# A change to a kernel

A Trainium2 kernel in raw Bass. Each change is traced through the code before it is run; then its result is given, and at the end why.

## The inputs

From the reference program:

~~~python
kernel_name = 'mk_conv_seq_d2_conv_nchw96_r4_490bd8'
~~~

The reference program's inputs, by name, type and shape:

~~~text
x: float32 [4, 24, 64, 64]
L0_conv_rpb_table: float32 [225, 3]
L0_conv_qkv_w: float32 [72, 24]
L0_conv_qkv_b: float32 [72]
L0_conv_proj_w: float32 [24, 24]
L0_conv_proj_b: float32 [24]
L0_conv_norm1_g: float32 [24]
L0_conv_norm1_b: float32 [24]
L0_conv_norm2_g: float32 [24]
L0_conv_norm2_b: float32 [24]
L0_conv_pin_w: float32 [126, 24]
L0_conv_dw_w: float32 [126, 1, 3, 3]
L0_conv_pout_w: float32 [24, 63]
L1_conv_w1: float32 [24, 24]
L1_conv_b1: float32 [24]
L1_conv_g1: float32 [24]
L1_conv_be1: float32 [24]
L1_conv_m1: float32 [24]
L1_conv_v1: float32 [24]
L1_conv_wg: float32 [48, 48]
L1_conv_bg: float32 [48]
L1_conv_gg: float32 [48]
L1_conv_beg: float32 [48]
L1_conv_mg: float32 [48]
L1_conv_vg: float32 [48]
L1_conv_w2: float32 [24, 48]
L1_conv_b2: float32 [24]
L1_conv_g2: float32 [24]
L1_conv_be2: float32 [24]
L1_conv_m2: float32 [24]
L1_conv_v2: float32 [24]
L1_conv_wf1: float32 [96, 24]
L1_conv_bf1: float32 [96]
L1_conv_wf2: float32 [24, 96]
L1_conv_bf2: float32 [24]
~~~

## The kernel

This version passes the check below. Parts that the changes do not touch are left out, as marked.

~~~python
from contextlib import ExitStack
import concourse.bass as bass
from concourse import mybir
F32 = mybir.dt.float32
F32R = mybir.dt.float32r
ALU = mybir.AluOpType
ACT = mybir.ActivationFunctionType
AX = mybir.AxisListType
B, C, H, W = 4, 24, 64, 64
NT = H * W
WS, SHIFT = 8, 4
NH, HD = 3, 8
HID = 63
BC = B * C
G2 = 2 * C
F4 = 4 * C
CH = 512
NCH = NT // CH
WT = WS * WS
NREG = 4
KX = BC + 1 + NREG
TOK = CH // 128
GR = TOK * B
TA, TB = 5, 4
# ... lines 25 to 34 stand in the diff
PACK_AT, _at = {}, 0
for _name, (_r, _c) in PACK.items():
# ... lines 37 to 43 stand in the diff
    scratch = nc.dram_tensor("scratch", [B, C * NT], F32, kind="Internal").ap()
    with ExitStack() as ctx:
        def sb(stack, name, shape, dt=F32):
            return stack.enter_context(nc.sbuf_tensor(name, shape, dt))
        def sem(name):
            return ctx.enter_context(nc.semaphore(name))
        psum = ctx.enter_context(nc.psum_tensor("psum", [128, 8 * 512], F32))
        def bank(n, cols=512):
            return psum[:, 512 * n:512 * n + cols]
# ... lines 53 to 60 stand in the diff
            r, c = PACK[name]
            a = PACK_AT[name]
            return pk[0:r, a + c0:a + (c if c1 is None else c1)]
        def vec(n):
            return wt("vecs", n, n + 1)
        att = ExitStack()
        xin = sb(att, "xin", [KX, NT])
        xtok = sb(att, "xtok", [128, NCH, GR * C])
        biasr = sb(att, "biasr", [128, 2, 2, NH * WT], F32R)
        posr = sb(att, "posr", [128, 128], F32R)
        cen = sb(att, "cen", [128, 2, GR, C])
        cen2 = sb(att, "cen2", [128, 2, GR, C])
        sqr = sb(att, "sqr", [128, 2, GR, C])
        sums = sb(att, "sums", [128, 2, GR])
        squares = sb(att, "squares", [128, 2, GR])
        var = sb(att, "var", [128, 2, GR])
        rstd = sb(att, "rstd", [128, 2, GR])
        power = sb(att, "power", [128, GR])
        xhat = sb(att, "xhat", [128, TOK, BC])
        gained = sb(att, "gained", [128, GR, C])
        ytok = sb(att, "ytok", [128, 2, GR, C])
        xs = sb(att, "xs", [KX, 2, CH])
        stq = sb(att, "stq", [128, 2, 2, WS, 128])
        kmv = sb(att, "kmv", [128, 2, WS, NH, WT])
        val = sb(att, "val", [128, 2, WS // 2, 2, 3, VW])
        diff = sb(att, "diff", [128, 2, 2, 2 * NH * WT])
        mx = sb(att, "mx", [128, 2, 2 * NH])
        pt = sb(att, "pt", [128, 2, 768])
        rz = sb(att, "rz", [128, 2, 12, 2])
        ot = sb(att, "ot", [128, 2, 2, 12, 16])
        mt = sb(att, "mt", [BC + 1, CH])
        x1s = sb(att, "x1s", [BC, 2, 8, W])
# ... lines 93 to 99 stand in the diff
        x2 = sb(last, "x2", [BC, NT])
        h = sb(last, "h", [BC, NT])
        hmin = sb(last, "hmin", [BC, 2, W])
        hpart = sb(last, "hpart", [BC, 2, 2, W])
        wmin = sb(last, "wmin", [BC, H, 2])
        near = sb(last, "near", [BC, 2, 8, W])
        xj = sb(last, "xj", [BC, 2, CH])
        gg = sb(last, "gg", [BC, 2, 2, CH])
        x3 = sb(last, "x3", [BC, 2, CH])
# ... lines 109 to 115 stand in the diff
        shift_made, shift_ready = sem("shift_made"), sem("shift_ready")
        sum_ready, cen_ready, sqr_ready, ssq_ready, var_ready, rstd_ready, xhat_ready, xs_turned, xs_ready = (
            sem(n) for n in ("sum_ready", "cen_ready", "sqr_ready", "ssq_ready", "var_ready", "rstd_ready",
                             "xhat_ready", "xs_turned", "xs_ready"))
        rows_ready = sem("rows_ready")
        x1_turned, sum2_ready, cen2_ready, sqr2_ready, ssq2_ready, var2_ready, rstd2_ready = (
            sem(n) for n in ("x1_turned", "sum2_ready", "cen2_ready", "sqr2_ready", "ssq2_ready", "var2_ready",
                             "rstd2_ready"))
        gained_ready, norm2_ready, y_ready = sem("gained_ready"), sem("norm2_ready"), sem("y_ready")
        y_stored = [sem(f"y_stored{par}") for par in range(2)]
        q_made, k_made, stq_ready, kmv_ready = (sem(n) for n in ("q_made", "k_made", "stq_ready", "kmv_ready"))
        v0_made, v1_made, val_ready = sem("v0_made"), sem("v1_made"), sem("val_ready")
        scores_made, max_ready, diff_ready, turned, probs_ready, mixed = (
            sem(n) for n in ("scores_made", "max_ready", "diff_ready", "turned", "probs_ready", "mixed"))
        rz_ready, ot_ready, out_turned, mt_ready, projected, x1s_ready, x1_ready = (
            sem(n) for n in ("rz_ready", "ot_ready", "out_turned", "mt_ready", "projected", "x1s_ready", "x1_ready"))
        borders, stack_in, edged = sem("borders"), [sem(f"stack_in{j}") for j in range(2)], sem("edged")
        conv_made, gelu_ready, gated_ready = sem("conv_made"), sem("gelu_ready"), sem("gated_ready")
        pout_made, x2_ready, w1_made, h_ready = sem("pout_made"), sem("x2_ready"), sem("w1_made"), sem("h_ready")
        hpart_ready, hmin_ready = sem("hpart_ready"), sem("hmin_ready")
        near_ready, xj_ready, wg_made, gg_ready = (
            sem(n) for n in ("near_ready", "xj_ready", "wg_made", "gg_ready"))
        w2_made, x3_ready, wf1_made, gf_ready, wf2_made, yo_ready = (
            sem(n) for n in ("w2_made", "x3_ready", "wf1_made", "gf_ready", "wf2_made", "yo_ready"))
        stored = [sem(f"stored{par}") for par in range(2)]
        S1, T1, S2, T2, SG, TG, BF = 0, 1, 2, 3, 4, 5, 6
        R1, R2, RG = 9, 10, 11
        def col(n, rows=BC):
            return small[0:rows, n:n + 1]
        def wait(eng, s, count):
            if isinstance(count, int) and count <= 0:
                return
            eng.wait_ge(s, count)
        def chunk(buf, n):
            return buf[:, bass.ts(n, CH)]
# ... lines 151 to 169 stand in the diff
                        sp.dma_start(dst.rearrange("(k p) c -> p k c", p=128),
                                     ytok[:, par].rearrange("p (k b) c -> p k b c", b=B)[:, k0:k0 + k, b, :])\
                            .then_inc(y_stored[par], 16)
            store_y(0, 0)
            store_y(1, 1)
            with sp.Fori(1, 3) as i:
# ... lines 176 to 194 stand in the diff
                sp.dma_start(out_rows[:, c * CH:(c + 1) * CH], yo[:, c % 2, :]).then_inc(stored[c % 2], 16)
            for par in range(2):
                sp.wait_ge(stored[par], 16 * NCH // 2)
        @block.gpsimd
        def _(pool):
            g = nc.gpsimd
            g.memset(stq[:], 0.0)
            g.memset(power[:], -0.5).then_inc(y_stored[0], 16 * B)
            g.memset(mt[:], 1.0).then_inc(y_stored[1], 16 * B)
            g.memset(val[:], 0.0).then_inc(zeroed, 1)
            pool.wait_ge(zeroed, 1)
            blocks = val[:, :, :, :, :, :].rearrange("k a t p n c -> k (a t p n) c")
            for x in range(2):
# ... lines 208 to 217 stand in the diff
            def second_norm(i, par):
                m = 2 * i + par
                pool.wait_ge(cen2_ready, m + 1)
                g.tensor_tensor(gained[:, :, :], cen2[:, par],
                                wt("gain2").unsqueeze(1).to_broadcast([128, GR, C]), ALU.mult)\
# ... lines 223 to 242 stand in the diff
                    root(0, m + 3, var_ready, rstd_ready)
                if second:
                    second_norm(i - 1, par)
                if before:
                    keep_x1(m - 1, 1 - par)
# ... lines 248 to 252 left out
            step(3, 0, first=False)
            step(3, 1, first=False)
# ... lines 255 to 257 left out
            def sub_near(c, par):
                pool.wait_ge(near_ready, 2 * (c + 1))
                wait(pool, wg_made, c - 1)
                g.tensor_tensor(xj[:, par, :], chunk(h, c), near[:, par].rearrange("p r w -> p (r w)"),
                                ALU.subtract).then_inc(xj_ready, 1)
# ... lines 263 to 268 left out
        def _(pe):
            mm = nc.tensor.matmul
            def make_qk(m, par):
                pe.wait_ge(xs_ready, m + 1)
                wait(pe, rows_ready, m + 1)
                wait(pe, x1s_ready, m - 2)
                mm(bank(6), wt("wq"), xs[:, par, :], start=True, stop=True).then_inc(q_made, 1)
                mm(bank(7), wt("wk"), xs[:, par, :], start=True, stop=True).then_inc(k_made, 1)
# ... lines 277 to 284 left out
            def turn_xhat(m):
                pe.wait_ge(xhat_ready, m + 1)
                for k in range(TOK):
                    l = nc.tensor.transpose(bank(7)[0:BC, 128 * k:128 * k + 128], xhat[:, k, :], wt("eye"))
                l.then_inc(xs_turned, 1)
# ... lines 290 to 309 left out
            def turn(t, w0):
                pe.wait_ge(diff_ready, 2 * (t + 1))
                wait(pe, probs_ready, t)
                for p in range(2):
                    for k in range(3):
                        at = 384 * p + 128 * k
# ... lines 316 to 318 left out
            def mix(m, l, par):
                t = 4 * m + l
                if l == 0:
                    pe.wait_ge(val_ready, m + 1)
# ... lines 323 to 326 left out
                for p in range(2):
                    for k in range(3):
                        at, src = VW * (6 * (l % 2) + 3 * p + k), 384 * p + 128 * k
# ... lines 330 to 339 left out
            def project(m):
                pe.wait_ge(mt_ready, m + 1)
                src = mt[:, :].rearrange("k (t j q) -> k j t q", j=2, q=WT)
                dst = bank(6)[0:BC].rearrange("k (t e q) -> k e t q", e=2, q=WT)
                for e in range(2):
                    for j in range(2):
                        at = BC * (2 * e + j)
                        l = mm(dst[:, e], wt("wproj", at, at + BC), src[:, j], start=(j == 0), stop=(j == 1))
                l.then_inc(projected, 1)
            def attend(m, par, coming=True, after=True, before=True, second=True):
                for l in range(4):
                    t = 4 * m + l
                    if after or l < 3:
                        turn(t + 1, (2 * l + 2) % WS)
                    if after or l < 2:
# ... lines 355 to 359 left out
                    if l == 0 and after:
                        make_qk(m + 1, 1 - par)
                    if l == 1 and after:
                        make_v(m + 1, 1 - par)
                    if l == 2:
                        pe.wait_ge(val_ready, m + 2 if after else m + 1)
# ... lines 366 to 369 left out
                    if l == 3:
                        if before:
                            project(m - 1)
                        if coming:
                            if second:
# ... lines 375 to 394 stand in the diff
                attend(2 * i, 0)
                attend(2 * i + 1, 1)
            attend(6, 0, coming=False)
            attend(7, 1, coming=False, after=False)
            pe.wait_ge(cen2_ready, 6)
# ... lines 400 to 404 left out
            turn_x1(7, 1)
            pe.wait_ge(folded, 1)
            pe.wait_ge(cen2_ready, 8)
            for b in range(B):
                pe.wait_ge(edged, b + 1)
# ... lines 410 to 417 stand in the diff
                for u in range(4):
                    n = 4 * i + u
                    wait(pe, x2_ready, n - 3)
                    for p in range(2):
                        l = mm(bank(u)[0:BC], wt("pout", BC * p, BC * p + BC), chunk(gated[:, p, :], n),
                               start=(p == 0), stop=(p == 1))
                    l.then_inc(pout_made, 1)
                for u in range(4):
# ... lines 426 to 428 left out
                    mm(bank(4 + u)[0:BC], wt("w1"), chunk(x2, n), start=True, stop=True).then_inc(w1_made, 1)
            pe.wait_ge(h_ready, NCH)
            def grapher_in(c, par):
                pe.wait_ge(xj_ready, c + 1)
                wait(pe, gg_ready, 2 * c)
                for p in range(2):
                    cols = (BC * p, BC * p + BC)
                    mm(bank(p)[0:BC], wt("wgh", *cols), chunk(h, c), start=True, stop=False)
                    l = mm(bank(p)[0:BC], wt("wgx", *cols), xj[:, par, :], start=False, stop=True)
# ... lines 438 to 451 left out
            def mlp_out(c, par):
                pe.wait_ge(gf_ready, c + 1)
                wait(pe, yo_ready, c)
                for f in range(3):
                    l = mm(bank(6)[0:BC], wt("wf2", BC * f, BC * f + BC), gf[:, par, f, :],
                           start=(f == 0), stop=(f == 2))
                l.then_inc(wf2_made, 1)
            for f in range(3):
                l = mm(bank(7)[:, f:f + 1], wt("wf1", 128 * f, 128 * f + 128), col(T2), start=True, stop=True)
# ... lines 461 to 472 left out
                    mlp_in(c, par)
            grapher_out(7, 1)
            mlp_out(6, 0)
            mlp_in(7, 1)
            mlp_out(7, 1)
# ... lines 478 to 487 stand in the diff
                    wait(act, ssq_ready, m)
                a(sqr[:, k], (cen2 if k else cen)[:, par], ACT.Square).then_inc(done, 1)
            def take_xs(m, par):
                act.wait_ge(xs_turned, m + 1)
                wait(act, v1_made, m - 1)
                a(xs[0:BC, par, :], bank(7)[0:BC], ACT.Identity, bias=vec(V_N1B), scale=vec(V_N1G))\
                    .then_inc(xs_ready, 1)
            def take_qk(m, par):
                act.wait_ge(q_made, m + 1)
                wait(act, scores_made, WS * (m - 1))
                for b in range(B):
                    rows = slice(32 * b, 32 * b + 32)
                    l = a(stq[rows, par, b // 2, :, 64 * (b % 2):64 * (b % 2) + 64],
                          bank(6)[rows].rearrange("p (w t) -> p w t", t=WT), ACT.Copy,
                          scale=wt("scales", 3, 4)[rows])
                l.then_inc(stq_ready, 1)
                act.wait_ge(k_made, m + 1)
                for i in range(NH):
                    base = kmv[:, par, 0, i, :]
                    dst = bass.AP(base.tensor, base.offset, [
                        base.ap[0], [2 * NH * WT, WS // 2], [NH * WT + (NH - 1 - 2 * i) * WT, 2], [1, WT]])
                    l = a(dst, bank(7).rearrange("p (w e t) -> p w e t", e=2, t=WT), ACT.Copy,
                          scale=wt("scales", i, i + 1))
                l.then_inc(kmv_ready, 1)
            def take_v(m, par):
# ... lines 513 to 521 left out
                l.then_inc(val_ready, 1)
            def take_out(m):
                act.wait_ge(out_turned, m + 1)
                wait(act, projected, m)
                a(mt[0:BC, :], bank(6)[0:BC], ACT.Copy).then_inc(mt_ready, 1)
# ... lines 527 to 530 left out
            def attend(m, par, coming=True, after=True, before=True, second=True):
                for l in range(4):
                    if after or l < 3:
                        exps(4 * m + l + 1, (l + 1) % 2)
                    if l == 0 and after:
                        take_qk(m + 1, 1 - par)
                    if l == 1:
                        if coming:
                            square(0, m + 2, par, cen_ready, sqr_ready)
                        if after:
# ... lines 541 to 543 left out
                    if l == 3:
                        if second:
                            square(1, m - 2, par, cen2_ready, sqr2_ready)
                        if coming:
# ... lines 548 to 558 stand in the diff
            with act.Fori(1, 3) as i:
                attend(2 * i, 0)
                attend(2 * i + 1, 1)
            attend(6, 0, coming=False)
            attend(7, 1, coming=False, after=False)
# ... lines 564 to 573 stand in the diff
                    n = 4 * i + u
                    act.wait_ge(w1_made, n + 1)
                    a(chunk(h, n), bank(4 + u)[0:BC], ACT.Identity, bias=col(T1), scale=col(S1)).then_inc(h_ready, 1)
            def gelu_g(c, par):
                act.wait_ge(wg_made, c + 1)
                wait(act, w2_made, c - 1)
                for p in range(2):
                    a(gg[:, par, p, :], bank(p)[0:BC], ACT.Gelu, bias=col(TG), scale=col(SG)).then_inc(gg_ready, 1)
            def gelu_f(c, par):
                act.wait_ge(wf1_made, c + 1)
                wait(act, wf2_made, c - 1)
                for f in range(3):
                    l = a(gf[:, par, f, :], bank(3 + f), ACT.Gelu, bias=small[:, BF + f:BF + f + 1])
# ... lines 587 to 600 left out
        def _(dve):
            v = nc.vector
            def centre(k, m, par):
                if k == 0:
                    src = (xtok[:, m, :] if isinstance(m, int) else xtok[:, bass.ds(m, 1), :].rearrange(
                        "p a n -> p (a n)")).rearrange("p (g c) -> p g c", c=C)
                    wait(dve, xhat_ready, m - 1)
                    wait(dve, cen_ready, m)
                    summed, done, dst = sum_ready, cen_ready, cen[:, par]
                else:
                    src = bank(7)[:, 0:TOK * BC].rearrange("p (g c) -> p g c", c=C)
                    dve.wait_ge(x1_turned, m + 1)
                    if isinstance(m, int) and m >= 5:
                        dve.wait_ge(y_ready, m - 1)
                    summed, done, dst = sum2_ready, cen2_ready, cen2[:, par]
                v.tensor_reduce(sums[:, k, :], src, AX.X, ALU.add).then_inc(summed, 1)
                dve.wait_ge(summed, m + 1)
                v.scalar_tensor_tensor(dst, sums[:, k, :].unsqueeze(2).to_broadcast([128, GR, C]), -1.0 / C, src,
                                       ALU.mult, ALU.add).then_inc(done, 1)
            def variance(k, m):
                squared_, summed, done = ((sqr_ready, ssq_ready, var_ready), (sqr2_ready, ssq2_ready, var2_ready))[k]
                dve.wait_ge(squared_, m + 1)
                v.tensor_reduce(squares[:, k, :], sqr[:, k], AX.X, ALU.add).then_inc(summed, 1)
                dve.wait_ge(summed, m + 1)
                v.tensor_scalar(var[:, k, :], squares[:, k, :], 1.0 / C, LN_EPS, ALU.mult, ALU.add).then_inc(done, 1)
            def normalise(k, m, par):
                deviation = rstd[:, k, :].unsqueeze(2).to_broadcast([128, GR, C])
                if k == 0:
                    dve.wait_ge(rstd_ready, m + 1)
                    wait(dve, xs_turned, m)
                    v.tensor_tensor(xhat[:, :, :].rearrange("p k (b c) -> p (k b) c", c=C), cen[:, par],
                                    deviation, ALU.mult).then_inc(xhat_ready, 1)
                else:
# ... lines 634 to 677 stand in the diff
                for w in (w0, w0 + 1):
                    dve.wait_ge(scores_made, WS * m + w + 1)
                    v.tensor_reduce(mx[:, w % 2, :], by_head(w), AX.X, ALU.max).then_inc(max_ready, 1)
                wait(dve, turned, 4 * m + w0 // 2 - 1)
                for w in (w0, w0 + 1):
                    dve.wait_ge(max_ready, WS * m + w + 1)
                    dst = diff[:, (w0 // 2) % 2, :, NH * WT * (w % 2):NH * WT * (w % 2 + 1)]
                    v.tensor_tensor(dst.rearrange("p i (h k) -> p i h k", k=WT),
                                    by_head(w).rearrange("p (i h) k -> p i h k", i=2),
                                    mx[:, w % 2, :].rearrange("p (i h) -> p i h", i=2).unsqueeze(3)
                                    .to_broadcast([128, 2, NH, WT]), ALU.subtract).then_inc(diff_ready, 1)
            def divide(m, half, par):
                g = 2 * m + half
                dve.wait_ge(mixed, 2 * g + 2)
                o = bank(4 + half, 12 * VW).rearrange("p (n c) -> p n c", c=VW)
                v.reciprocal(rz[:, half], o[:, :, 4 * HD:4 * HD + 2]).then_inc(rz_ready, 1)
                dve.wait_ge(rz_ready, g + 1)
                wait(dve, out_turned, m - 1)
                for j in range(2):
                    rows = slice(64 * j, 64 * j + 64)
                    l = v.tensor_tensor(ot[rows, par, half].rearrange("p n (x d) -> p n x d", d=HD),
                                        o[rows, :, 2 * HD * j:2 * HD * j + 2 * HD]
                                        .rearrange("p n (x d) -> p n x d", d=HD),
                                        rz[rows, half].unsqueeze(3).to_broadcast([64, 12, 2, HD]), ALU.mult)
                l.then_inc(ot_ready, 1)
            def residual(m, par):
                dve.wait_ge(projected, m + 1)
                if isinstance(m, int) and m >= 5:
                    dve.wait_ge(x1_ready, m - 1)
                src = bank(6)[0:BC].rearrange("p (w r s) -> p w r s", r=WS, s=WS)
                add = chunk(xin[0:BC], m).rearrange("p (w r s) -> p w r s", r=WS, s=WS)
# ... lines 709 to 715 left out
            def copy_rows(m, par):
                wait(dve, v1_made, m - 1)
                v.tensor_copy(xs[BC:KX, par, :], chunk(xin[BC:KX], m)).then_inc(rows_ready, 1)
            def attend(m, par, coming=True, after=True, before=True, second=True):
                def ahead(l):
                    if after or l < 2:
                        subtract_max(m if l < 2 else m + 1, (2 * l + 4) % WS)
                ahead(0)
                if before:
                    divide(m - 1, 1, 1 - par)
                if coming:
                    centre(0, m + 2, par)
                ahead(1)
                if coming:
                    variance(0, m + 2)
                    copy_rows(m + 2, par)
                ahead(2)
                divide(m, 0, par)
                if coming:
                    normalise(0, m + 2, par)
                if second:
                    centre(1, m - 2, par)
                ahead(3)
                if second:
# ... lines 740 to 760 stand in the diff
            residual(7, 1)
            centre(1, 7, 1)
            variance(1, 7)
# ... lines 764 to 778 stand in the diff
                    u = NCH * b + c
# ... lines 780 to 787 stand in the diff
                part = hmin if n == 0 else hpart[:, n % 2]
                v.tensor_reduce(part[:, :, :], here.rearrange("p (r q w) -> p q w r", q=2, w=W), AX.X, ALU.min)\
                    .then_inc(hpart_ready, 1)
# ... lines 791 to 797 stand in the diff
                for u in range(4):
                    n = 4 * i + u
                    dve.wait_ge(pout_made, n + 1)
                    v.tensor_tensor(chunk(x2, n), bank(u)[0:BC],
                                    x1[:, 8 * n:8 * n + 8, :].rearrange("p r w -> p (r w)"), ALU.add)\
# ... lines 803 to 806 left out
            v.tensor_tensor(small[:, BF:BF + 3], bank(7)[:, 0:3], wt("bf1"), ALU.add).then_inc(shift_ready, 1)
            def nearest(c, par):
                wait(dve, xj_ready, c - 1)
                for q in range(2):
                    wm = wmin[:, bass.ts(c, 8), :].rearrange("p (r q) x -> p q r x", q=2)[:, q]
                    v.tensor_tensor(near[:, par].rearrange("p (r q) (w x) -> p q r w x", q=2, x=2)[:, q],
                                    hmin[:, q, :].rearrange("p (w x) -> p w x", x=2).unsqueeze(1)
                                    .to_broadcast([BC, 4, W // 2, 2]),
                                    wm.unsqueeze(2).to_broadcast([BC, 4, W // 2, 2]), ALU.min)\
                        .then_inc(near_ready, 1)
            def add_shortcut(c, par):
                dve.wait_ge(w2_made, c + 1)
                wait(dve, wf1_made, c - 1)
                v.scalar_tensor_tensor(x3[:, par, :], bank(2)[0:BC], col(S2), chunk(x2, c), ALU.mult, ALU.add)\
                    .then_inc(x3_ready, 1)
            def finish(i, par):
                dve.wait_ge(wf2_made, 2 * i + par + 1)
                wait(dve, stored[par], 16 * i)
                v.tensor_scalar(yo[:, par, :], bank(6)[0:BC], vec(V_BF2), None, ALU.add).then_inc(yo_ready, 1)
# ... lines 826 to 841 left out
def lay_out(a):
    import numpy as np
    f = np.float32
    img, half = np.arange(B), np.arange(2)
    def blocks(w, rows=None, cols=None):
        o, n = w.shape
        m = np.zeros((B * n, B * o), f)
# ... lines 849 to 859 stand in the diff
    for r in range(NREG):
        feat[1 + r] = region == r
    qkv_w, qkv_b = a["L0_conv_qkv_w"], a["L0_conv_qkv_b"]
    p = {n: np.zeros(shape, f) for n, shape in PACK.items()}
    for b in range(B):
        rows = slice(C * b, C * b + C)
        p["wq"][rows, 32 * b:32 * b + C] = qkv_w[0:C].T
        p["wk"][rows, 32 * b:32 * b + C] = qkv_w[C:2 * C].T
        p["wv"][rows, rows] = qkv_w[2 * C:].T
        p["wq"][BC, 32 * b:32 * b + C] = qkv_b[0:C]
        p["wk"][BC, 32 * b:32 * b + C] = qkv_b[C:2 * C]
        p["wv"][BC, rows] = qkv_b[2 * C:]
        for r in range(NREG):
            p["wq"][BC + 1 + r, 32 * b + C + r] = 1.0
            p["wk"][BC, 32 * b + C + r] = MASKED
            p["wk"][BC + 1 + r, 32 * b + C + r] = -MASKED
            p["scales"][32 * b + C + r, :] = 1.0
        for i in range(NH):
            p["scales"][32 * b + HD * i:32 * b + HD * i + HD, i] = 1.0
        p["scales"][32 * b:32 * b + C, 3] = HD ** -0.5
        pair, j = divmod(b, 2)
        for y, (odd, i) in enumerate(place for halves in PLACES for place in halves):
            at, to = 2 * C * pair + HD * y, BC * (2 * odd + j) + C * b
            p["wproj"][at:at + HD, to:to + C] = a["L0_conv_proj_w"][:, HD * i:HD * i + HD].T
        for odd in range(2):
# ... lines 885 to 892 left out
    at = (y[:, None] - y[None, :] + WS - 1) * (2 * WS - 1) + z[:, None] - z[None, :] + WS - 1
    p["rpb"][:] = a["L0_conv_rpb_table"][at].transpose(0, 2, 1).reshape(WT, NH * WT)
    p["posi"][:] = np.tile(np.eye(WT, dtype=f), (2, 2))
# ... lines 896 to 899 left out
    for n, name in enumerate(per_channel):
        p["vecs"][:, n] = np.tile(a[name], B)
    p["gain2"][:], p["shift2"][:] = a["L0_conv_norm2_g"], a["L0_conv_norm2_b"]
    p["vecs"][:, V_BNEPS] = BN_EPS
    for n, name in enumerate(["bg", "gg", "beg", "mg", "vg"]):
        p["vecs_g"][:, n] = np.tile(a["L1_conv_" + name], 2)
    p["bf1"][:] = np.tile(a["L1_conv_bf1"], B).reshape(3, 128).T
    pin, taps = a["L0_conv_pin_w"], a["L0_conv_dw_w"].reshape(2 * HID, 9)
    for part in range(2):
        outs, src = slice(64 * part, 64 * part + HID), slice(HID * part, HID * part + HID)
# ... lines 910 to 916 left out
    for n, (first, count) in enumerate(((0, TA), (TA, TB))):
# ... lines 918 to 920 left out
    pack = np.zeros((128, PACK_W), f)
    for n, (r, c) in PACK.items():
        pack[0:r, PACK_AT[n]:PACK_AT[n] + c] = p[n]
    tokens = x.reshape(BC, NT // 128, 128).transpose(2, 1, 0).reshape(128, -1)
# ... lines 925 to 935 left out
~~~

## The check

Each version is built for the chip and then run in the instruction-level simulator with its race detector on. The run must end, and the outputs must be finite and agree with the reference within bounds. A version can fail by a data race, a semaphore race, a deadlock, NaN or inf, wrong values, a read of memory that it has not written, or a refusal by the build. The simulator fills memory that was never written with NaN and refuses most reads of bytes that still belong to an earlier tile.

## Change 1, to the kernel above

~~~diff
--- before.py
+++ after.py
@@ -25,10 +25,11 @@
 MASKED = -100.0
 LN_EPS, BN_EPS = 1e-5, 1e-5
 PACK = {
-    "wq": (KX, 128), "wk": (KX, 128), "wv": (KX, BC), "scales": (128, 4),
-    "rpb": (WT, NH * WT), "posi": (128, 128), "eye": (128, 128),
-    "wproj": (BC + 1, 4 * BC), "vecs": (BC, 15), "gain2": (128, C), "shift2": (128, C), "edge": (C * TA, 4),
-    "vecs_g": (BC, 5), "bf1": (128, 3), "pin": (C * TA, 127), "dwa": (C * TA, 127), "dwb": (C * TB, 127),
+    "eye": (128, 128), "wq": (KX, 128), "wk": (KX, 128), "wv": (KX, BC), "scales": (128, 4),
+    "vecs": (BC, 15), "vecs_g": (BC, 5),
+    "rpb": (WT, NH * WT), "posi": (128, 128),
+    "wproj": (BC + 1, 4 * BC), "gain2": (128, C), "shift2": (128, C), "edge": (C * TA, 4),
+    "bf1": (128, 3), "pin": (C * TA, 128), "dwa": (C * TA, 128), "dwb": (C * TB, 128),
     "pout": (128, 2 * BC), "w1": (BC, BC), "wgh": (BC, 2 * BC), "wgx": (BC, 2 * BC),
     "w2": (BC, 2 * BC), "wf1": (BC, B * F4), "wf2": (128, 3 * BC),
 }
@@ -37,7 +38,9 @@
     PACK_AT[_name] = _at
     _at += _c
 PACK_W = _at
+PACK_LOADS = (0, PACK_AT["rpb"], PACK_AT["wproj"], PACK_W)
 (V_N1G, V_N1B, V_B1, V_G1, V_BE1, V_M1, V_V1, V_B2, V_G2, V_BE2, V_M2, V_V2, V_BF2, V_BNEPS) = range(14)
+EARLY = (H - SHIFT - WS) * W * C // NT
 PLACES = (((0, 0), (0, 1)), ((0, 2), (1, 2)), ((1, 1), (1, 0)))
 VW = 2 * 2 * HD + 2
 def build(nc, xw, xt, feat, pack, out):
@@ -53,8 +56,8 @@
         pk = sb(ctx, "pk", [128, PACK_W])
         x1 = sb(ctx, "x1", [BC, H, W])
         small = sb(ctx, "small", [128, 16])
-        wca = sb(ctx, "wca", [C * TA, 127])
-        wcb = sb(ctx, "wcb", [C * TB, 127])
+        wca = sb(ctx, "wca", [C * TA, 128])
+        wcb = sb(ctx, "wcb", [C * TB, 128])
         sta = sb(ctx, "sta", [C * TA, 2, NT])
         stb = sb(ctx, "stb", [C * TB, 2, NT])
         def wt(name, c0=0, c1=None):
@@ -93,7 +96,7 @@
         att.close()
         late = ExitStack()
         gated = sb(late, "gated", [128, 2, NT])
-        gel = sb(late, "gel", [HID, 4, CH])
+        gel = sb(late, "gel", [64, 4, CH])
         late.close()
         last = ExitStack()
         _gated = sb(last, "gated_below", [128, 2, NT])
@@ -109,7 +112,8 @@
         gf = sb(last, "gf", [128, 2, 3, CH])
         yo = sb(last, "yo", [BC, 2, CH])
         last.close()
-        pack_in, x_in, feat_in = sem("pack_in"), sem("x_in"), sem("feat_in")
+        first_x_in, x_in, channels_in, rows_in = (sem(n) for n in ("first_x_in", "x_in", "channels_in", "rows_in"))
+        first_in, bias_in, weights_in = sem("first_in"), sem("bias_in"), sem("weights_in")
         zeroed = sem("zeroed")
         bias_high, bias_ready = sem("bias_high"), sem("bias_ready")
         roots_ready, folding, folded = sem("roots_ready"), sem("folding"), sem("folded")
@@ -151,19 +155,36 @@
         def tap_range(t):
             off = (t // 3 - 1) * W + t % 3 - 1
             return max(0, -off), max(0, off), NT - abs(off)
+        def y_count(m):
+            return 16 * B * (m // 2 + 2 + (m % 2 == 0))
+        def load_copies(queue, b, taps, c0, c1):
+            src = scratch[b].rearrange("(c n) -> c n", c=C)
+            for t in taps:
+                stack, k = (sta, t) if t < TA else (stb, t - TA)
+                d0, s0, n = tap_range(t)
+                queue.dma_start(stack[C * k + c0:C * k + c1, b % 2, d0:d0 + n], src[c0:c1, s0:s0 + n])\
+                    .then_inc(stack_in[b % 2], 16)
+        def stack_count(b):
+            return 16 * (TA + TB) * (b // 2 + 1 + (b % 2 == 0))
         block = ctx.enter_context(nc.Block())
         @block.sync
         def _(sp):
-            sp.dma_start(xtok[:, :, :].rearrange("p m n -> p (m n)"), xt).then_inc(x_in, 16)
-            sp.dma_start(pk[:, :], pack).then_inc(pack_in, 16)
-            sp.dma_start(xin[BC:KX, :], feat).then_inc(feat_in, 16)
-            sp.dma_start(xin[0:BC, :], xw).then_inc(feat_in, 16)
+            tokens = xtok[:, :, :].rearrange("p m n -> p (m n)")
+            two = 2 * GR * C
+            p0, p1, p2, p3 = PACK_LOADS
+            sp.dma_start(tokens[:, 0:two], xt[:, 0:two]).then_inc(first_x_in, 16)
+            sp.dma_start(pk[:, p0:p1], pack[:, p0:p1]).then_inc(first_in, 16)
+            sp.dma_start(xin[BC:KX, :], feat).then_inc(rows_in, 16)
+            sp.dma_start(pk[:, p1:p2], pack[:, p1:p2]).then_inc(bias_in, 16)
+            sp.dma_start(tokens[:, two:], xt[:, two:]).then_inc(x_in, 16)
+            sp.dma_start(pk[:, p2:p3], pack[:, p2:p3]).then_inc(weights_in, 16)
+            sp.dma_start(xin[0:BC, :], xw).then_inc(channels_in, 16)
             def store_y(m, par):
                 sp.wait_ge(y_ready, m + 1)
-                at = (8 * m + SHIFT) * W
+                at = (8 * m - SHIFT) * W
                 parts = [(0, TOK, at)]
-                if isinstance(m, int) and m == NCH - 1:
-                    parts = [(0, TOK // 2, at), (TOK // 2, TOK // 2, 0)]
+                if isinstance(m, int) and m == 0:
+                    parts = [(0, TOK // 2, NT + at), (TOK // 2, TOK // 2, 0)]
                 for k0, k, token in parts:
                     for b in range(B):
                         dst = scratch[b].rearrange("(t c) -> t c", c=C)[bass.ds(token, 128 * k), :]
@@ -176,19 +197,17 @@
                 store_y(2 * i, 0)
                 store_y(2 * i + 1, 1)
             store_y(6, 0)
+            sp.wait_ge(borders, 1)
+            sp.wait_ge(y_stored[0], y_count(6))
+            sp.wait_ge(y_stored[1], y_count(5))
+            load_copies(sp, 0, range(TA + TB), 0, EARLY)
             store_y(7, 1)
-            sp.wait_ge(borders, 1)
-            sp.wait_ge(y_stored[0], 16 * B * 5)
-            sp.wait_ge(y_stored[1], 16 * B * 6)
-            for b in range(B):
+            sp.wait_ge(y_stored[1], y_count(7))
+            load_copies(sp, 0, range(TA), EARLY, C)
+            for b in range(1, B):
                 if b >= 2:
                     sp.wait_ge(conv_made, NCH * (b - 1))
-                src = scratch[b].rearrange("(c n) -> c n", c=C)
-                for t in range(TA + TB):
-                    stack, k = (sta, t) if t < TA else (stb, t - TA)
-                    d0, s0, n = tap_range(t)
-                    sp.dma_start(stack[C * k:C * k + C, b % 2, d0:d0 + n], src[:, s0:s0 + n])\
-                        .then_inc(stack_in[b % 2], 16)
+                load_copies(sp, b, range(TA + TB), 0, C)
             out_rows = out.rearrange("b c h w -> (b c) (h w)")
             for c in range(NCH):
                 sp.wait_ge(yo_ready, c + 1)
@@ -208,10 +227,6 @@
                 l = g.memset(blocks[64 * x:64 * x + 64, :, 2 * 2 * HD + x:2 * 2 * HD + x + 1], 1.0)
             l.then_inc(zeroed, 1)
             pool.wait_ge(zeroed, 2)
-            for stack in (sta, stb):
-                g.memset(stack[:, :, 0:W + 1], 0.0)
-                l = g.memset(stack[:, :, NT - W - 1:NT], 0.0)
-            l.then_inc(borders, 1)
             def root(k, n, varied, done):
                 pool.wait_ge(varied, n)
                 g.tensor_tensor(rstd[:, k, :], var[:, k, :], power[:, :], ALU.pow).then_inc(done, 1)
@@ -223,20 +238,26 @@
                     .then_inc(gained_ready, 1)
                 root(1, m + 1, var2_ready, rstd2_ready)
                 pool.wait_ge(norm2_ready, m + 1)
-                pool.wait_ge(y_stored[par], 16 * B * (i + 1))
+                first = isinstance(i, int) and i == 0
+                pool.wait_ge(y_stored[par], 16 * B * (i + (1 if par or first else 2)))
                 g.tensor_tensor(ytok[:, par], cen2[:, par],
                                 wt("shift2").unsqueeze(1).to_broadcast([128, GR, C]), ALU.add)\
                     .then_inc(y_ready, 1)
             def keep_x1(m, par):
                 pool.wait_ge(x1s_ready, m + 1)
-                r0 = 8 * m + SHIFT
-                if isinstance(m, int) and m == NCH - 1:
-                    g.tensor_copy(x1[:, r0:H, :], x1s[:, par, 0:H - r0])
-                    g.tensor_copy(x1[:, 0:SHIFT, :], x1s[:, par, H - r0:8]).then_inc(x1_ready, 1)
+                r0 = 8 * m - SHIFT
+                if isinstance(m, int) and m == 0:
+                    g.tensor_copy(x1[:, H - SHIFT:H, :], x1s[:, par, 0:SHIFT])
+                    g.tensor_copy(x1[:, 0:8 - SHIFT, :], x1s[:, par, SHIFT:8]).then_inc(x1_ready, 1)
                 else:
                     g.tensor_copy(x1[:, bass.ds(r0, 8), :], x1s[:, par]).then_inc(x1_ready, 1)
             root(0, 1, var_ready, rstd_ready)
             root(0, 2, var_ready, rstd_ready)
+            for stack in (sta, stb):
+                g.memset(stack[:, :, 0:W + 1], 0.0)
+                l = g.memset(stack[:, :, NT - W - 1:NT], 0.0)
+            l.then_inc(borders, 1)
+            pool.wait_ge(weights_in, 16)
             def step(i, par, first=True, before=True, second=True):
                 m = 2 * i + par
                 if first:
@@ -375,20 +396,20 @@
                                 pe.wait_ge(cen2_ready, m - 1)
                             turn_xhat(m + 2)
                     mix(m, l, par)
-            pe.wait_ge(pack_in, 16)
+            pe.wait_ge(first_in, 16)
             turn_xhat(0)
-            pe.wait_ge(xs_ready, 1)
-            turn_xhat(1)
-            pe.wait_ge(xs_ready, 2)
             pe.wait_ge(zeroed, 2)
             make_qk(0, 0)
             make_v(0, 0)
             pe.wait_ge(bias_ready, 1)
             scores(0, 0, 0)
             scores(0, 1, 0)
+            pe.wait_ge(val_ready, 1)
+            turn_xhat(1)
             turn(0, 0)
             scores(0, 2, 0)
             scores(0, 3, 0)
+            pe.wait_ge(weights_in, 16)
             attend(0, 0, before=False, second=False)
             attend(1, 1, second=False)
             with pe.Fori(1, 3) as i:
@@ -410,8 +431,8 @@
                 for c in range(NCH):
                     u = NCH * b + c
                     wait(pe, gated_ready, u - 3)
-                    mm(bank(u % 4)[0:127], wca[:, :], chunk(sta[:, b % 2], c), start=True, stop=False)
-                    mm(bank(u % 4)[0:127], wcb[:, :], chunk(stb[:, b % 2], c), start=False, stop=True)\
+                    mm(bank(u % 4), wca[:, :], chunk(sta[:, b % 2], c), start=True, stop=False)
+                    mm(bank(u % 4), wcb[:, :], chunk(stb[:, b % 2], c), start=False, stop=True)\
                         .then_inc(conv_made, 1)
             pe.wait_ge(gated_ready, B * NCH)
             for i in range(2):
@@ -478,10 +499,6 @@
         @block.scalar
         def _(act):
             a = nc.scalar.activation
-            act.wait_ge(pack_in, 16)
-            a(col(R1), vec(V_V1), ACT.Sqrt, bias=vec(V_BNEPS))
-            a(col(R2), vec(V_V2), ACT.Sqrt, bias=vec(V_BNEPS))
-            a(col(RG), wt("vecs_g", 4, 5), ACT.Sqrt, bias=vec(V_BNEPS)).then_inc(roots_ready, 1)
             def square(k, m, par, centred, done):
                 act.wait_ge(centred, m + 1)
                 if k == 0:
@@ -548,11 +565,15 @@
                             take_xs(m + 2, par)
             square(0, 0, 0, cen_ready, sqr_ready)
             square(0, 1, 1, cen_ready, sqr_ready)
+            act.wait_ge(first_in, 16)
+            a(col(R1), vec(V_V1), ACT.Sqrt, bias=vec(V_BNEPS))
+            a(col(R2), vec(V_V2), ACT.Sqrt, bias=vec(V_BNEPS))
+            a(col(RG), wt("vecs_g", 4, 5), ACT.Sqrt, bias=vec(V_BNEPS)).then_inc(roots_ready, 1)
             take_xs(0, 0)
-            take_xs(1, 1)
             act.wait_ge(zeroed, 2)
             take_qk(0, 0)
             take_v(0, 0)
+            take_xs(1, 1)
             exps(0, 0)
             attend(0, 0, before=False, second=False)
             attend(1, 1, second=False)
@@ -564,10 +585,12 @@
             square(1, 6, 0, cen2_ready, sqr2_ready)
             take_out(7)
             square(1, 7, 1, cen2_ready, sqr2_ready)
+            act.wait_ge(y_stored[1], y_count(7))
+            load_copies(act, 0, range(TA, TA + TB), EARLY, C)
             for u in range(B * NCH):
                 act.wait_ge(conv_made, u + 1)
                 wait(act, gated_ready, u - 3)
-                a(gel[:, u % 4, :], bank(u % 4)[0:HID], ACT.Gelu).then_inc(gelu_ready, 1)
+                a(gel[:, u % 4, :], bank(u % 4)[0:64], ACT.Gelu).then_inc(gelu_ready, 1)
             act.wait_ge(folded, 1)
             for i in range(2):
                 for u in range(4):
@@ -634,44 +657,6 @@
                     dve.wait_ge(rstd2_ready, m + 1)
                     dve.wait_ge(gained_ready, m + 1)
                     v.tensor_tensor(cen2[:, par], gained[:, :, :], deviation, ALU.mult).then_inc(norm2_ready, 1)
-            dve.wait_ge(x_in, 16)
-            for m in range(2):
-                centre(0, m, m)
-            variance(0, 0)
-            normalise(0, 0, 0)
-            variance(0, 1)
-            normalise(0, 1, 1)
-            dve.wait_ge(pack_in, 16)
-            v.tensor_copy(posr[:, :], wt("posi"))
-            for odd in range(2):
-                for i in range(NH):
-                    at = WT * (NH - 1 - i if odd else i)
-                    for p in range(2):
-                        l = v.tensor_copy(biasr[0:WT, odd, p, at:at + WT], wt("rpb", WT * i, WT * i + WT))
-            l.then_inc(bias_high, 1)
-            dve.wait_ge(bias_high, 1)
-            for odd in range(2):
-                for i in range(NH):
-                    at = WT * (NH - 1 - i if odd else i)
-                    for p in range(2):
-                        l = v.tensor_tensor(biasr[64:128, odd, p, at:at + WT], wt("rpb", WT * i, WT * i + WT),
-                                            biasr[0:WT, odd, p, at:at + WT].bitcast(F32), ALU.subtract)
-            l.then_inc(bias_ready, 1)
-            dve.wait_ge(roots_ready, 1)
-            v.reciprocal(small[0:BC, R1:RG + 1], small[0:BC, R1:RG + 1]).then_inc(folding, 1)
-            dve.wait_ge(folding, 1)
-            norms = ((S1, R1, vec(V_G1), vec(V_B1), vec(V_M1), vec(V_BE1), T1),
-                     (S2, R2, vec(V_G2), vec(V_B2), vec(V_M2), vec(V_BE2), T2),
-                     (SG, RG, wt("vecs_g", 1, 2), wt("vecs_g", 0, 1), wt("vecs_g", 3, 4), wt("vecs_g", 2, 3), TG))
-            for s, r, gain, b0, mean, beta, t in norms:
-                v.tensor_tensor(col(s), col(r), gain, ALU.mult)
-                l = v.tensor_tensor(col(t), b0, mean, ALU.subtract)
-            l.then_inc(folding, 1)
-            dve.wait_ge(folding, 2)
-            for s, r, gain, b0, mean, beta, t in norms:
-                l = v.scalar_tensor_tensor(col(t), col(t), col(s), beta, ALU.mult, ALU.add)
-            v.tensor_tensor(wca[:, :], wt("pin"), wt("dwa"), ALU.mult)
-            v.tensor_tensor(wcb[:, :], wt("pin")[0:C * TB], wt("dwb"), ALU.mult).then_inc(folded, 1)
             def subtract_max(m, w0):
                 def by_head(w):
                     return bank(w % 2, 2 * NH * WT).rearrange("p (g k) -> p g k", k=WT)
@@ -740,21 +725,60 @@
                     variance(1, m - 2)
                 if before:
                     residual(m - 1, 1 - par)
+                if not after:
+                    divide(m, 1, par)
                 if second:
                     normalise(1, m - 2, par)
-            dve.wait_ge(feat_in, 32)
+            dve.wait_ge(first_x_in, 16)
+            centre(0, 0, 0)
+            centre(0, 1, 1)
+            variance(0, 0)
+            dve.wait_ge(rows_in, 16)
             copy_rows(0, 0)
             copy_rows(1, 1)
+            dve.wait_ge(first_in, 16)
+            dve.wait_ge(bias_in, 16)
+            v.tensor_copy(posr[:, :], wt("posi"))
+            places = [(odd, p, WT * i, WT * (NH - 1 - i if odd else i))
+                      for odd in range(2) for i in range(NH) for p in range(2)]
+            for odd, p, src, at in places:
+                l = v.tensor_copy(biasr[0:WT, odd, p, at:at + WT], wt("rpb", src, src + WT))
+            l.then_inc(bias_high, 1)
+            normalise(0, 0, 0)
+            variance(0, 1)
+            dve.wait_ge(bias_high, 1)
+            for odd, p, src, at in places:
+                l = v.tensor_tensor(biasr[64:128, odd, p, at:at + WT], wt("rpb", src, src + WT),
+                                    biasr[0:WT, odd, p, at:at + WT].bitcast(F32), ALU.subtract)
+            l.then_inc(bias_ready, 1)
+            normalise(0, 1, 1)
             subtract_max(0, 0)
             subtract_max(0, 2)
+            dve.wait_ge(x_in, 16)
             attend(0, 0, before=False, second=False)
+            dve.wait_ge(weights_in, 16)
+            dve.wait_ge(channels_in, 16)
+            dve.wait_ge(roots_ready, 1)
+            v.reciprocal(small[0:BC, R1:RG + 1], small[0:BC, R1:RG + 1]).then_inc(folding, 1)
+            dve.wait_ge(folding, 1)
+            norms = ((S1, R1, vec(V_G1), vec(V_B1), vec(V_M1), vec(V_BE1), T1),
+                     (S2, R2, vec(V_G2), vec(V_B2), vec(V_M2), vec(V_BE2), T2),
+                     (SG, RG, wt("vecs_g", 1, 2), wt("vecs_g", 0, 1), wt("vecs_g", 3, 4), wt("vecs_g", 2, 3), TG))
+            for s, r, gain, b0, mean, beta, t in norms:
+                v.tensor_tensor(col(s), col(r), gain, ALU.mult)
+                l = v.tensor_tensor(col(t), b0, mean, ALU.subtract)
+            l.then_inc(folding, 1)
+            dve.wait_ge(folding, 2)
+            for s, r, gain, b0, mean, beta, t in norms:
+                l = v.scalar_tensor_tensor(col(t), col(t), col(s), beta, ALU.mult, ALU.add)
+            v.tensor_tensor(wca[:, :], wt("pin"), wt("dwa"), ALU.mult)
+            v.tensor_tensor(wcb[:, :], wt("pin")[0:C * TB], wt("dwb"), ALU.mult).then_inc(folded, 1)
             attend(1, 1, second=False)
             with dve.Fori(1, 3) as i:
                 attend(2 * i, 0)
                 attend(2 * i + 1, 1)
             attend(6, 0, coming=False)
             attend(7, 1, coming=False, after=False)
-            divide(7, 1, 1)
             centre(1, 6, 0)
             variance(1, 6)
             normalise(1, 6, 0)
@@ -764,15 +788,13 @@
             normalise(1, 7, 1)
             def edges(b):
                 j = b % 2
-                dve.wait_ge(stack_in[j], 16 * (TA + TB) * (b // 2 + 1))
+                dve.wait_ge(stack_in[j], stack_count(b))
                 for n, (stack, rows) in enumerate(((sta, C * TA), (stb, C * TB))):
                     image = stack[:, j].rearrange("k (h w) -> k h w", w=W)
                     for side, w in enumerate((0, W - 1)):
                         l = v.tensor_scalar(image[:, :, w:w + 1], image[:, :, w:w + 1],
                                             wt("edge", 2 * n + side, 2 * n + side + 1)[0:rows], None, ALU.mult)
                 l.then_inc(edged, 1)
-            v.memset(gated[:], 0.0).then_inc(hpart_ready, 1)
-            dve.wait_ge(hpart_ready, 1)
             edges(0)
             for b in range(B):
                 for c in range(NCH):
@@ -780,8 +802,8 @@
                     if c == NCH // 2 and b + 1 < B:
                         edges(b + 1)
                     dve.wait_ge(gelu_ready, u + 1)
-                    v.tensor_tensor(gated[64 * (b % 2):64 * (b % 2) + HID, b // 2, c * CH:(c + 1) * CH],
-                                    bank(u % 4)[64:64 + HID], gel[:, u % 4, :], ALU.mult).then_inc(gated_ready, 1)
+                    v.tensor_tensor(gated[64 * (b % 2):64 * (b % 2) + 64, b // 2, c * CH:(c + 1) * CH],
+                                    bank(u % 4)[64:128], gel[:, u % 4, :], ALU.mult).then_inc(gated_ready, 1)
             def parity_minima(n):
                 dve.wait_ge(h_ready, n + 1)
                 here = chunk(h, n)
@@ -791,7 +813,7 @@
                 v.tensor_reduce(wmin[:, 8 * n:8 * n + 8, :], here.rearrange("p (r x q) -> p r q x", q=2, x=W // 2),
                                 AX.X, ALU.min)
                 if n:
-                    dve.wait_ge(hpart_ready, n + 2)
+                    dve.wait_ge(hpart_ready, n + 1)
                     v.tensor_tensor(hmin[:, :, :], hmin[:, :, :], hpart[:, n % 2], ALU.min).then_inc(hmin_ready, 1)
                     dve.wait_ge(hmin_ready, n)
             for i in range(2):
@@ -849,11 +871,11 @@
         for b in range(B):
             m[n * b:n * b + n, o * b:o * b + o] = w.T
         return m
-    x = np.roll(a["x"], (-SHIFT, -SHIFT), axis=(2, 3))
+    x = np.roll(a["x"], (WS - SHIFT, -SHIFT), axis=(2, 3))
     x = x.reshape(BC, H // WS, WS, W // WS, WS).transpose(0, 1, 3, 2, 4).reshape(BC, NT)
     last_row = np.arange(H) >= H - SHIFT
     last_col = np.arange(W) >= W - SHIFT
-    region = (2 * last_row[:, None] + last_col[None, :]).reshape(H // WS, WS, W // WS, WS)
+    region = (2 * np.roll(last_row, WS)[:, None] + last_col[None, :]).reshape(H // WS, WS, W // WS, WS)
     region = region.transpose(0, 2, 1, 3).reshape(NT)
     feat = np.zeros((1 + NREG, NT), f)
     feat[0] = 1.0
~~~

### Trace

1. The hunks, in order.
- PACK is reordered. `pin`, `dwa` and `dwb` grow to 128 columns, and PACK_LOADS and EARLY = (52*64*24)//4096 = 19 are added.
- `wca` and `wcb` get 128 columns, and `gel` gets 64 rows.
- The load semaphores become first_x_in, x_in, channels_in, rows_in, first_in, bias_in and weights_in.
- y_count, load_copies and stack_count are new, and the sync loads are split.
- store_y uses rows 8m-4, with m=0 split in two. Image 0 is loaded in two phases, with part of it issued from the scalar queue.
- On Pool, the border memsets move after the roots, second_norm gets a new y_stored count, keep_x1 wraps at m=0, and a weights_in wait is added.
- On PE, turn_xhat(1) moves later and the conv writes 128 rows.
- On ACT, the Sqrts and take_xs(1) move.
- On DVE, the prologue is reordered, divide(7,1) moves into attend, the gated memset goes, products use 64 rows, and the hpart count drops by one.
- In lay_out, the row roll is now +4 and the region is rolled by 8.

2. Loads. The first pack part runs from eye through vecs_g, which covers turn_xhat, make_qk, take_xs and the Sqrts, all behind first_in=16. The second part is rpb and posi, read after `dve.wait_ge(bias_in, 16)`. The third is awaited by PE before attend(0), by Pool before the steps, and by DVE before folding. Tokens for m=0,1 come under first_x_in. centre(0,2) comes after x_in. residual(0) sits in attend(1), after channels_in. All closed.

3. Does moving turn_xhat(1) clobber bank 7? make_qk(0) writes k there, and ACT reads it in take_qk(0) before take_v(0). PE now does `pe.wait_ge(val_ready, 1)` before the turn, and ACT runs take_xs(1,1) after take_v(0). On DVE, normalise(0,1,1) waits rstd_ready 2 and xs_turned 1, and the latter was met by turn_xhat(0). PE's first scores need bias_ready, which DVE raises before normalise(0,1,1), so no cycle appears there.

4. DVE prologue: is sqr or var overwritten early? ACT's square(0,1) waits ssq_ready 1. variance(0,1) writes var after normalise(0,0), which waited rstd_ready 1. That holds.

5. Conv rows. Columns 63 and 127 of `pin` are zero, because outs are slices of HID=63 at 64*part. Channel 63 is therefore 0, its gelu is 0, and the product is 0. Each image writes 64 rows at 0 or 64, so all 128 rows of gated are written and the memset is not needed. Its hpart_ready increment goes too. At chunk n the count is n+1, matching `dve.wait_ge(hpart_ready, n + 1)`. The product has one PSUM and one SBUF input, which is legal for VectorE.

6. stack_in counts. Image 0 has 9 early copies, 5 from sync and 4 from scalar, so 18*16 = 288 = stack_count(0). Image 1 has 144. Image 2 has 27*16 = 432 = stack_count(2). They agree.

7. Early data. Channels 0..18 end at flat element 77824, which is token 3242. Chunk 6 ends at row 51, token 3327, so chunk 7 is not needed. Scalar waits only y_stored[1] >= 320, but sync issues store_y(7) after waiting y_stored[0] >= 384, so the even stores are ordered as well.

8. y_stored totals. `g.memset(power[:], -0.5).then_inc(y_stored[0], 16 * B)` gives 64, and mt gives y_stored[1] 64. Store 0 has two parts of four DMAs, +128, and every later store gives +64. y_count(6) = 64*6 = 384 = 64+128+192. y_count(5) = 256 and y_count(7) = 320. All correct.

9. What does Pool wait for before writing ytok? `first = isinstance(i, int) and i == 0`, then `pool.wait_ge(y_stored[par], 16 * B * (i + (1 if par or first else 2)))`. For par 0 and i=1 the need is one completed store: 64+128 = 192 = 64*3, right. For par 1 it is 64*(i+1), right. For i=0, par 0, only the seed 64 exists, and the right wait is 64*1, which needs `first` to be True.

10. Is `first` ever True on that trip? second_norm is called as `second_norm(i - 1, par)` from step(i, par), so m=0 comes from step(1, 0). The lines that call the first steps are left out. The printed ones are `step(3, 0, first=False)` and `step(3, 1, first=False)`. PE, ACT, DVE and sync each peel m=0,1 and run `Fori(1, 3)`, and Pool's helpers use `isinstance(m, int)` and `bass.ds(r0, 8)`, the signs of register indices. Five omitted lines fit two peeled steps plus a two-step Fori(1, 3). That is inference, not a printed line. Under it, i - 1 is a register expression, so `first` is False although its value is 0.

11. The trip with numbers. At Pool loop i=1, par 0, register value 0, the wait is 16*4*(0+2) = 128 on y_stored[0], which holds 64. The next increment comes from store_y(0, 0), behind `sp.wait_ge(y_ready, 1)`. y_ready is raised only by the add behind Pool's wait. Pool waits on sync and sync waits on Pool. DVE and PE then stall on later roots and rows. This occurs on every schedule if the loop is a Fori. With a Python-unrolled step(1, ·), the wait would be 64 and pass.

12. keep_x1 at m=0 is called from step(0, 1), which fits a peeled integer trip, so its wrap branch is taken: rows 60..63 from x1s rows 0..3, and rows 0..3 from rows 4..7. Later r0 = 4, 12, ... 52, ending at row 59. The host roll of +4 rows and the region roll by 8 agree with this.

13. divide(7,1) inside attend(7). It waits mixed 32 after residual(6). PE's project(6) precedes mix(7,3), and x1s_ready 7 comes from residual(6), issued before the divide. No cycle is seen in the printed lines.

14. Weighing. Counts, loads, banks and layout close. The one fault is the even-parity ytok wait on the m=0 trip: 128 is asked where 64 can exist, through an integer test that a loop register cannot satisfy. It depends on the omitted Pool loop being a Fori like the other engines', which the printed shape strongly suggests. The forecast is a hang on Pool and sync.

Verdict before the run: it deadlocks (chance of passing: 24 in 100).

### Result

The version deadlocked.

~~~text
DeadlockException: Deadlock detected!
simulate(): machine quiescent with 7 timeline(s) still parked — deadlock:
  Core 0: SP waits for PL, PL waits for SP.
  The program has branches, so an instruction said to be still to come may never run.
  Core 0: SP is stuck at I-60 (DMACopy, kernel.py:191): y_ready (Sem134) is 0 and must be >= 1. PL I-268 (TensorTensor, kernel.py:243) would add 1, but PL is stuck at it; 5 more instructions would add to it.
  Core 0: PL is stuck at I-268 (TensorTensor, kernel.py:243): y_stored0 (Sem135) is 64 and must be >= 128. SP I-60 (DMACopy, kernel.py:191) would add 16, but SP is stuck at it; 15 more instructions would add to it.
  Core 0: DVE is stuck at I-2513 (EventSemaphore, just before kernel.py:654): rstd_ready (Sem120) is 5 and must be >= 6. PL I-251 (TensorTensor, kernel.py:232) adds 1 on each pass of its loop, and PL is stuck in that loop at I-268; 1 more instruction would add to it.
  Core 0: ACT is stuck at I-1784 (Activation, kernel.py:506): cen2_ready (Sem127) is 1 and must be >= 2. DVE I-2367 (TensorScalarPtr, kernel.py:641) adds 1 on each pass of its loop, and DVE is stuck in that loop at I-2513; 5 more instructions would add to it.
  Core 0: PE is stuck at I-1045 (RegisterAlu, just before kernel.py:309): cen2_ready (Sem127) is 1 and must be >= 2. DVE I-2367 (TensorScalarPtr, kernel.py:641) adds 1 on each pass of its loop, and DVE is stuck in that loop at I-2513; 5 more instructions would add to it.
~~~

## Trying a fix

Steps 10 and 11 found it: PL I-268 needs y_stored0 at 128 and has 64; SP I-60 needs y_ready at 1. The repair must supply 64, then 192, from register values 0 and 1, affinely, without an integer test, keeping the integer-trip counts.

~~~diff
--- before.py
+++ after.py
@@ -239,6 +239,11 @@
                 root(1, m + 1, var2_ready, rstd2_ready)
                 pool.wait_ge(norm2_ready, m + 1)
-                first = isinstance(i, int) and i == 0
-                pool.wait_ge(y_stored[par], 16 * B * (i + (1 if par or first else 2)))
+                if par:
+                    stores = i + 1
+                elif isinstance(i, int) and i > 0:
+                    stores = i + 2
+                else:
+                    stores = 2 * i + 1
+                pool.wait_ge(y_stored[par], 16 * B * stores)
                 g.tensor_tensor(ytok[:, par], cen2[:, par],
                                 wt("shift2").unsqueeze(1).to_broadcast([128, GR, C]), ALU.add)\
~~~

Register values 0 and 1 now give 64 and 192, exactly the seed and the seed plus the eight DMAs of store 0. Integer values 2 and 3 keep 256 and 320, and odd parity keeps its count. The formula relies on the likely loop range of two passes. A race or wrong value in the conv or tail, which the hang hid, remains the main risk; the printed counts there agree. Chance of passing: 84 in 100.

The patched version passed the check.

The pass confirms that the hang is gone and the stores and conv behind it agree with the reference; the patched version was not run on a chip. The patch cures the fault and gives up neither order nor overlap. The text before the diff asks for a repair "without an integer test", which is stricter than needed: only the register trips must do without one. The patch keeps `isinstance(i, int) and i > 0` to pick the formula, since `2 * i + 1` would ask for 320 and 448 at integers 2 and 3, where 256 and 320 can arrive. Register value 1 rests on left-out lines. Peeling that Pool trip would also do.

## Why change 1 failed

A semaphore wait must ask for no more than can arrive before the instruction behind it. A Python test on the type of an index is settled at build time, so a register whose value is 0 takes the branch for registers.

In the kernel before the change, each store that Pool waited for added the same `16 * B`, so one affine count, `16 * B * (i + 1)`, served registers and integers alike. The split store was m=7, the last, after every Pool wait.

A chip would hang too: the code's waits cannot be met, and the Trainium skill's page "Debugging Trainium Hangs" names unsatisfiable semaphore waits as a cause.

The trace in hindsight. Steps 9, 10 and 11 decided it, and what they say of the cause holds. Step 11 was wrong on a side point: it left out ACT and gave roots and rows as what DVE and PE stall on. The messages put DVE at `rstd_ready`, a root, but PE and ACT at `cen2_ready`, which has 1 and must be 2.

Step 10 rested on left-out lines for the Pool loop. "PL is stuck in that loop at I-268" settles it as a runtime loop. `rstd_ready` 5 also fits two early roots plus those of `step(0, 0)`, `step(0, 1)` and the first loop trip. That the loop makes two passes stays an inference, which the pass fits.

Step 5 leaned on unprinted fills of `pin`, and step 13 on partly hidden PE lines. The failing run never got that far; the patched version keeps both and passes.

To carry over. When a change makes one loop trip add a different amount to a semaphore, evaluate each wait's count with the type its index really has. An `isinstance(i, int)` special case is lost if the trip is reached as `i - 1` inside a register loop.
